# Conditioned channel mixing, then a top-two mixture-of-experts layer with residual

A Trainium2 kernel in raw Bass, and a series of changes to it. Each change is traced through the code, then its result is given.

The first block streams token tiles in groups of `G` = 4: the sync engine loads `xs`, the tensor engine multiplies by block-diagonal condition matrices, and the scalar engine copies the product to `ys` and stores it to `y_dram`. The transposed product is split into high and low parts for the gate matmuls, whose logits pass through `psG`, `LT` and `psR` to the vector engine, which picks two experts per token and derives slot addresses from the ranks. The gpsimd engine scatters token numbers into `table`, while stores and DRAM copies place `x` in `out`. The second block gathers rows tile by tile, multiplies them with split expert weights, and scatter-adds the halved relu results into `out`. Counting semaphores order all engines, and the loops are software-pipelined, so each engine works on different groups within one turn.

## The inputs

The reference program's inputs, by name, type and shape:

~~~text
x: float32 [64, 64, 1024]
itok_B_0_15: int32 [64]
L0_cond_weights: float32 [16, 64, 64]
L0_ffn_W_gate: float32 [1024, 8]
L0_ffn_b_gate: float32 [8]
L0_ffn_W_e: float32 [8, 1024, 1024]
L0_ffn_b_e: float32 [8, 1024]
~~~

## The kernel

This version passes the check below.

~~~python
from contextlib import ExitStack
import numpy as np
import concourse.bass as bass
from concourse import mybir
from concourse.alu_op_type import AluOpType as ALU
P = 128
F32, F32R, BF16 = mybir.dt.float32, mybir.dt.float32r, mybir.dt.bfloat16
I32, U32 = mybir.dt.int32, mybir.dt.uint32
ACTF = mybir.ActivationFunctionType
AX = mybir.AxisListType
BANK = 512
class Chain:
    def __init__(self, eng, sem):
        self.eng, self.sem, self.base, self.n = eng, sem, 0, 0
    def turn(self, base):
        self.base, self.n = base, 0
    def __call__(self, ins):
        self.n += 1
        ins.then_inc(self.sem, 1)
        self.eng.wait_ge(self.sem, self.base + self.n)
def build(nc, x, itok, cond_w, gate_w, gate_b, exp_w, exp_b, out, y_dram, table):
    B, C, D = x.shape
    NCOND = cond_w.shape[0]
    E, _, H = exp_w.shape
    TOK = B * C
    PAIR = P // C
    KD = D // P
    NH = H // BANK
    NTILE = TOK // P
    G = 4
    NG = NTILE // G
    STORED = NG - 3
    COPY = 2 * P
    TPE = TOK // P
    NT = 2 * TOK // P + E - 1
    NL = NT + 2
    COLS = E * TPE
    ACOLS = COLS + TPE + E
    RAW = 4
    HALF = RAW * H
    SURE = 2 * TOK // P
    x_rows = x.rearrange("b c t -> (b c) t")
    w_rows = exp_w.rearrange("e (k p) h -> (e k p) h", p=P)
    with ExitStack() as both:
        def sb(ctx, name, shape, dt=F32):
            return ctx.enter_context(nc.sbuf_tensor(name, shape, dt))
        def pb(ctx, name, shape, dt=F32):
            return ctx.enter_context(nc.psum_tensor(name, shape, dt))
        def sem(name):
            return both.enter_context(nc.semaphore(name))
        w_hi = sb(both, "w_hi", [P, 4 * HALF], F32R)
        w_lo = sb(both, "w_lo", [P, 4 * HALF], F32R)
        raw = sb(both, "raw", [P, RAW, H])
        rows = sb(both, "rows", [P, G, D])
        idx_g = sb(both, "idx_g", [P, 2], U32)
        ident = sb(both, "ident", [P, P])
        idx_all = sb(both, "idx_all", [P, ACOLS], U32)
        tile_e = sb(both, "tile_e", [1, NL], I32)
        tile_s = sb(both, "tile_s", [1, NL], I32)
        tiles_n = sb(both, "tiles_n", [1, 1], I32)
        tile_c = sb(both, "tile_c", [1, NL], I32)
        s_raw = [sem(f"s_raw{i}") for i in range(RAW)]
        s_dve = sem("s_dve")
        s_hi = sem("s_hi")
        s_split = sem("s_split")
        s_yg = [sem(f"s_yg{i}") for i in range(2)]
        s_ixg = sem("s_ixg")
        s_copy = sem("s_copy")
        s_sp = sem("s_sp")
        s_step = sem("s_step")
        def load_chunk(sp, row, k):
            sp.dma_start(raw[:, k % RAW, :], w_rows[bass.ds(row, P), :]).then_inc(s_raw[k % RAW], 16)
        def split_hi(act, h):
            for k in range(RAW):
                at = (h % 4) * HALF + k * H
                act.wait_ge(s_raw[k], h * 16 + 16)
                nc.scalar.copy(w_hi[:, bass.ds(at, H)], raw[:, k, :]).then_inc(s_hi, 1)
        def split_lo(dve, h):
            for k in range(RAW):
                at = (h % 4) * HALF + k * H
                dve.wait_ge(s_raw[k], h * 16 + 16)
                dve.wait_ge(s_hi, h * RAW + (k + 1))
                nc.vector.tensor_tensor(w_lo[:, bass.ds(at, H)], raw[:, k, :], w_hi[:, bass.ds(at, H)],
                                        ALU.subtract).then_inc(s_split, 1)
        def gather(pool, t, slot):
            c = pool.value_load(tile_c[0:1, bass.ds(t, 1)], min_val=0, max_val=ACOLS - 1)
            nc.gpsimd.tensor_copy(idx_g[:, slot:slot + 1], idx_all[:, bass.ds(c, 1)]).then_inc(s_ixg, 1)
            pool.wait_ge(s_ixg, t + 1)
            pool.sem_inc(s_step, 1)
            pool.indirect_dma_start(
                out=rows[:, slot, :], out_offset=None, in_=y_dram,
                in_offset=bass.IndirectOffsetOnAxis(ap=idx_g[:, slot:slot + 1], axis=0)
            ).then_inc(s_yg[slot], 16)
        with ExitStack() as ph:
            xs = rows
            ys = sb(ph, "ys", [P, G, D])
            bd = sb(ph, "bd", [P, G, P])
            cw = sb(ph, "cw", [P, NCOND, C])
            cond = sb(ph, "cond", [1, B], I32)
            wg = sb(ph, "wg", [P, KD, E])
            wg2 = sb(ph, "wg2", [P, KD, 2 * E], F32R)
            stack = sb(ph, "stack", [2 * E, E])
            LT = sb(ph, "LT", [2 * E, G * P])
            gb = sb(ph, "gb", [P, E])
            zero = raw[:, 0, :]
            warm = sb(ph, "warm", [1, 2])
            spare = raw[:, 1, 0:COLS].bitcast(U32)
            before = sb(ph, "before", [P, P], BF16)
            ones = sb(ph, "ones", [P, P], BF16)
            ones_f = sb(ph, "ones_f", [P, P])
            rev_i = sb(ph, "rev_i", [P, E], I32)
            rev = sb(ph, "rev", [P, E])
            it_i = sb(ph, "it_i", [1, NL], I32)
            it_f = sb(ph, "it_f", [1, NL])
            toks = sb(ph, "toks", [P, 2, G], U32)
            L = sb(ph, "L", [P, G, E])
            L2 = sb(ph, "L2", [P, G, E])
            eq = sb(ph, "eq", [P, G, E])
            top = sb(ph, "top", [P, G])
            w12 = sb(ph, "w12", [P, 2, G])
            oh = sb(ph, "oh", [P, 2, G, E])
            mask = sb(ph, "mask", [P, G, E], BF16)
            seen = sb(ph, "seen", [P, G + 1, E], BF16)
            picked = sb(ph, "picked", [P, 2, G, E])
            rank_f = sb(ph, "rank_f", [P, 2, G])
            rank = sb(ph, "rank", [P, 2, G], I32)
            rank_tile = sb(ph, "rank_tile", [P, 2, G], I32)
            rank_row = sb(ph, "rank_row", [P, 2, G], I32)
            col = sb(ph, "col", [P, 2, G])
            adr = sb(ph, "adr", [P, 2, 2, G], U32)
            cnt_f = sb(ph, "cnt_f", [1, E])
            cnt_i = sb(ph, "cnt_i", [1, E], I32)
            ntile_i = sb(ph, "ntile_i", [1, E], I32)
            ntile = sb(ph, "ntile", [1, E])
            base = sb(ph, "base", [1, E + 1])
            jump = sb(ph, "jump", [1, E])
            lists = cw[0:1, :, :].rearrange("p n c -> p (n c)")
            ge, gej = (lists[:, i * NL * (E - 1):(i + 1) * NL * (E - 1)].rearrange("p (t e) -> p t e", e=E - 1)
                       for i in range(2))
            sums = sb(ph, "sums", [1, 2, NL])
            halves = sb(ph, "halves", [1, NL])
            psY = [pb(ph, f"psY{i}", [P, D]) for i in range(2)]
            psT = pb(ph, "psT", [P, KD, P])
            psG = pb(ph, "psG", [P, BANK])
            psR = pb(ph, "psR", [P, BANK])
            ranks_at, sums_at = slice(0, G * E), slice(2 * G * E, 3 * G * E)
            def turned(w, g, s=None):
                at = w[:, bass.ds((g % 2) * (G * D) + 2 * HALF, G * D)].rearrange("p (k c) -> p k c", k=KD)
                return at if s is None else at[:, :, s * P:(s + 1) * P]
            s_xin = [sem(f"s_xin{i}") for i in range(G)]
            s_xout = [sem(f"s_xout{i}") for i in range(G)]
            s_yout = [sem(f"s_yout{i}") for i in range(G)]
            s_cw = sem("s_cw")
            s_gw = sem("s_gw")
            s_spare = sem("s_spare")
            s_const = sem("s_const")
            s_clr = sem("s_clr")
            s_bd0 = sem("s_bd0")
            s_bd = sem("s_bd")
            s_y = sem("s_y")
            s_yc = sem("s_yc")
            s_t = sem("s_t")
            s_thi = sem("s_thi")
            s_tc = sem("s_tc")
            s_gw2 = sem("s_gw2")
            s_g = sem("s_g")
            s_LT = sem("s_LT")
            s_u = sem("s_u")
            s_L = sem("s_L")
            s_mask = sem("s_mask")
            s_rank = sem("s_rank")
            s_rr = sem("s_rr")
            s_adr = sem("s_adr")
            s_sc = [sem(f"s_sc{i}") for i in range(2)]
            s_scd = sem("s_scd")
            s_tok = sem("s_tok")
            s_cnt = sem("s_cnt")
            s_list = sem("s_list")
            s_tab = sem("s_tab")
            with nc.Block() as block:
                @block.sync
                def _(sp):
                    def load(row, s):
                        sp.dma_start(xs[:, s, :], x_rows[bass.ds(row, P), :]).then_inc(s_xin[s], 16)
                    sp.dma_start(cond[:, :], itok).then_inc(s_cw, 16)
                    for i in range(PAIR):
                        sp.dma_start(cw[C * i:C * (i + 1), :, :],
                                     cond_w.rearrange("n c d -> c n d")).then_inc(s_cw, 16)
                    for s in range(G):
                        load(s * P, s)
                        if s == 0:
                            sp.dma_start(wg[:, :, :], gate_w.rearrange("(k p) e -> p k e", p=P)).then_inc(s_gw, 16)
                            sp.dma_start(gb[:, :], gate_b.partition_broadcast(P)).then_inc(s_gw, 16)
                    def turn(g, store):
                        for s in range(G + 2):
                            if s < G and store:
                                sp.wait_ge(s_xin[s], g * 16 + 16)
                                sp.dma_start(out[bass.ds((g * G + s) * P, P), :], xs[:, s, :]).then_inc(s_xout[s], 16)
                            r = s - 2
                            if r >= 0:
                                sp.wait_ge(s_y, (g * G + r + 1) + G)
                                if store:
                                    sp.wait_ge(s_xout[r], g * 16 + 16)
                                sp.sem_inc(s_sp, 1)
                                load(((g + 1) * G + r) * P, r)
                    with sp.Fori(0, STORED, 1) as g:
                        turn(g, True)
                    with sp.Fori(STORED, NG - 1, 1) as g:
                        turn(g, False)
                    sp.wait_ge(s_spare, 48)
                    for k in range(RAW):
                        load_chunk(sp, k * P, k)
                    first = STORED * G * P
                    copies = (TOK - first) // COPY
                    with sp.Fori(0, copies, 1) as i:
                        at = i * COPY + first
                        sp.dma_start(out[bass.ds(at, COPY), :], x_rows[bass.ds(at, COPY), :]).then_inc(s_copy, 16)
                        sp.wait_ge(s_copy, i * 16 + 16)
                        sp.sem_inc(s_sp, 1)
                    for k in range(RAW, KD):
                        sp.wait_ge(s_split, k - RAW + 1)
                        load_chunk(sp, k * P, k)
                    for s in range(G):
                        sp.wait_ge(s_xout[s], 16 * STORED)
                @block.gpsimd
                def _(pool):
                    own = Chain(pool, s_clr)
                    own(nc.gpsimd.memset(ident[:, :], 0.0))
                    nc.gpsimd.memset(ones[:, :], 1.0)
                    own(nc.gpsimd.memset(ones_f[:, :], 1.0))
                    nc.gpsimd.affine_select(out=ident[:, :], in_=ident[:, :], compare_op=ALU.not_equal, fill=1.0,
                                            base=0, pattern=[[-1, P]], channel_multiplier=1)
                    own(nc.gpsimd.affine_select(out=before[:, :], in_=ones_f[:, :], compare_op=ALU.is_gt, fill=0.0,
                                                base=0, pattern=[[1, P]], channel_multiplier=-1))
                    nc.gpsimd.iota(rev_i[:, :], pattern=[[-1, E]], base=E, channel_multiplier=0)
                    own(nc.gpsimd.iota(it_i[:, :], pattern=[[1, NL]], base=0, channel_multiplier=0))
                    pool.sem_inc(s_const, 1)
                    nc.gpsimd.iota(toks[:, :, :], pattern=[[G * P, 2], [P, G]], base=0, channel_multiplier=1)
                    nc.gpsimd.iota(spare, pattern=[[0, COLS]], base=TOK, channel_multiplier=1)
                    nc.gpsimd.iota(idx_all[:, :], pattern=[[0, ACOLS]], base=TOK, channel_multiplier=1)
                    own(nc.gpsimd.memset(zero, 0.0))
                    pool.sem_inc(s_scd, 2)
                    pool.dma_start(table.rearrange("(p c) o -> p (c o)", p=P), spare).then_inc(s_spare, 16)
                    pool.dma_start(y_dram[TOK:TOK + P, :], zero).then_inc(s_spare, 16)
                    pool.dma_start(out[TOK:TOK + P, :], zero).then_inc(s_spare, 16)
                    pool.wait_ge(s_spare, 48)
                    LAND = 16 * 2 * G
                    def turn(g, p, pairs):
                        pool.wait_ge(s_adr, g + 1)
                        pool.sem_inc(s_step, 1)
                        for r in range(2):
                            for s in range(G):
                                pool.indirect_dma_start(
                                    out=table, out_offset=bass.IndirectOffsetOnAxis(ap=adr[:, p, r, s:s + 1], axis=0),
                                    in_=toks[:, p, s:s + 1], in_offset=None).then_inc(s_sc[p], 16)
                        if pairs is not None:
                            pool.wait_ge(s_sc[1 - p], pairs * LAND)
                            pool.sem_inc(s_scd, 1)
                            nc.gpsimd.tensor_scalar(toks[:, 1 - p, :], toks[:, 1 - p, :], 2 * G * P, None,
                                                    ALU.add).then_inc(s_tok, 1)
                            pool.wait_ge(s_tok, g)
                    turn(0, 0, None)
                    turn(1, 1, 1)
                    with pool.Fori(1, NG // 2, 1) as i:
                        turn(i * 2, 0, i)
                        turn(i * 2 + 1, 1, i + 1)
                    pool.wait_ge(s_sc[1], NG // 2 * LAND)
                    pool.dma_start(idx_all[:, 0:COLS], table.rearrange("(p c) o -> p (c o)", p=P)).then_inc(s_tab, 16)
                    pool.wait_ge(s_tab, 16)
                    pool.wait_ge(s_list, 1)
                    pool.wait_ge(s_y, NTILE + G)
                    for s in range(G):
                        pool.wait_ge(s_xout[s], 16 * STORED)
                        pool.wait_ge(s_yout[s], 16 * NG)
                    for t in range(2):
                        gather(pool, t, t)
                @block.tensor
                def _(pe):
                    pe.sem_inc(s_y, G)
                    pe.sem_inc(s_g, 2)
                    def product(g, s):
                        n = g * G + s
                        pe.wait_ge(s_xin[s], g * 16 + 16)
                        pe.wait_ge(s_bd, (n + 1) * PAIR)
                        pe.wait_ge(s_yc, n + 1)
                        for h in range(D // BANK):
                            last = nc.tensor.matmul(psY[s % 2][:, h * BANK:(h + 1) * BANK], bd[:, s, :],
                                                    xs[:, s, h * BANK:(h + 1) * BANK], start=True, stop=True)
                        last.then_inc(s_y, 1)
                    def transposes(g, s):
                        n = g * G + s
                        pe.wait_ge(s_yc, n + 3)
                        for k in range(KD):
                            if k % (KD // 2) == 0:
                                pe.wait_ge(s_tc, n * 2 + (k // (KD // 2) + 1))
                            last = nc.tensor.transpose(psT[:, k, :], ys[:, s, k * P:(k + 1) * P], ident[:, :])
                            if k % (KD // 2) == KD // 2 - 1:
                                last.then_inc(s_t, 1)
                    def gate(g, part):
                        if part == 0:
                            pe.wait_ge(s_LT, g + 1)
                            pe.wait_ge(s_tc, (g * G + G + 1) * 2)
                        for k in range(part * (KD // 2), (part + 1) * (KD // 2)):
                            nc.tensor.matmul(psG[0:2 * E, :], wg2[:, k, :], turned(w_hi, g)[:, k, :],
                                             start=(k == 0), stop=False, skip_group_check=True)
                            last = nc.tensor.matmul(psG[0:E, :], wg2[:, k, 0:E], turned(w_lo, g)[:, k, :],
                                                    start=False, stop=(k == KD - 1), skip_group_check=True)
                        if part == 1:
                            last.then_inc(s_g, 1)
                    def unstack(g):
                        pe.wait_ge(s_LT, g + 2)
                        pe.wait_ge(s_rr, g + 1)
                        for s in range(G):
                            at = sums_at.start + s * E
                            last = nc.tensor.matmul(psR[:, at:at + E], LT[:, s * P:(s + 1) * P], stack[:, :],
                                                    start=True, stop=True)
                        last.then_inc(s_u, 1)
                    def ranks(g):
                        pe.wait_ge(s_mask, g + 1)
                        nc.tensor.matmul(psR[:, ranks_at], before[:, :], mask[:, :, :].rearrange("p g e -> p (g e)"),
                                         start=True, stop=False)
                        nc.tensor.matmul(psR[:, ranks_at], ones[:, :],
                                         seen[:, 0:G, :].rearrange("p g e -> p (g e)"),
                                         start=False, stop=True).then_inc(s_rank, 1)
                    def turn(g, first=False, second=False, last=False):
                        for s in range(G):
                            if not (last and s >= G - 2):
                                product(g + (s + 2) // G, (s + 2) % G)
                            if not (last and s == G - 1):
                                transposes(g + (s + 1) // G, (s + 1) % G)
                            if s in (0, 1) and not first:
                                gate(g - 1, s)
                            if s == 1 and not (first or second):
                                ranks(g - 2)
                            if s == 2 and not first:
                                unstack(g - 1)
                            if s == G - 1 and last:
                                ranks(g - 1)
                    product(0, 0)
                    product(0, 1)
                    pe.wait_ge(s_const, 1)
                    transposes(0, 0)
                    pe.wait_ge(s_gw2, 1)
                    turn(0, first=True)
                    turn(1, second=True)
                    with pe.Fori(2, NG - 1, 1) as g:
                        turn(g)
                    turn(NG - 1, last=True)
                    gate(NG - 1, 0)
                    gate(NG - 1, 1)
                    unstack(NG - 1)
                    ranks(NG - 1)
                    nc.tensor.matmul(psG[:, 0:E], ones[:, :], seen[:, G, :], start=True, stop=True).then_inc(s_cnt, 1)
                @block.scalar
                def _(act):
                    act.sem_inc(s_yc, 2)
                    act.sem_inc(s_LT, 1)
                    act.wait_ge(s_bd0, 1)
                    nc.scalar.activation(warm[:, :], warm[:, :], ACTF.Relu)
                    act.wait_ge(s_cw, 16 * (PAIR + 1))
                    act.wait_ge(s_bd0, 2)
                    regs = [act.alloc_register(f"cond{i}") for i in range(G * PAIR)]
                    def conditions(g):
                        act.load(regs, cond[0:1, bass.ds(g * (G * PAIR), G * PAIR)])
                    def diagonal(s):
                        for i in range(PAIR):
                            c = act.snap(regs[s * PAIR + i], min_val=0, max_val=NCOND - 1)
                            rows = slice(C * i, C * (i + 1))
                            nc.scalar.copy(bd[rows, s, C * i:C * (i + 1)],
                                           cw[rows, bass.ds(c, 1), :].rearrange("p o c -> p (o c)")).then_inc(s_bd, 1)
                    def high(g, s):
                        n = g * G + s
                        act.wait_ge(s_g, g + 1)
                        for b in range(2):
                            act.wait_ge(s_t, n * 2 + (b + 1))
                            ks = slice(b * (KD // 2), (b + 1) * (KD // 2))
                            nc.scalar.copy(turned(w_hi, g, s)[:, ks, :], psT[:, ks, :]).then_inc(s_thi, 1)
                    def logits_out(g):
                        act.wait_ge(s_g, g + 3)
                        nc.scalar.copy(LT[:, :], psG[0:2 * E, :]).then_inc(s_LT, 1)
                    def turn(g, first=False, last=False):
                        if not last:
                            conditions(g + 1)
                        for s in range(G):
                            n = g * G + s
                            act.wait_ge(s_y, n + 1 + G)
                            if not first:
                                act.wait_ge(s_yout[s], g * 16)
                            nc.scalar.copy(ys[:, s, :], psY[s % 2][:, :]).then_inc(s_yc, 1)
                            if not (first and s == 0):
                                high(g - (s == 0), (s - 1) % G)
                            act.wait_ge(s_yc, n + 3)
                            act.dma_start(y_dram[bass.ds(n * P, P), :], ys[:, s, :]).then_inc(s_yout[s], 16)
                            if s == G - 1 and not first:
                                logits_out(g - 1)
                            if not last:
                                diagonal(s)
                    conditions(0)
                    for s in range(G):
                        diagonal(s)
                    turn(0, first=True)
                    with act.Fori(1, NG - 1, 1) as g:
                        turn(g)
                    turn(NG - 1, last=True)
                    high(NG - 1, G - 1)
                    logits_out(NG - 1)
                    for h in range(2):
                        split_hi(act, h)
                    for s in range(G):
                        act.wait_ge(s_yout[s], 16 * NG)
                @block.vector
                def _(dve):
                    own = Chain(dve, s_dve)
                    V = nc.vector
                    V.memset(warm[:, :], 0.0).then_inc(s_bd0, 1)
                    V.memset(bd[:, :, :], 0.0).then_inc(s_bd0, 1)
                    dve.sem_inc(s_tc, 2)
                    dve.sem_inc(s_rr, 1)
                    own(V.memset(seen[:, :, :], 0.0))
                    dve.wait_ge(s_const, 1)
                    V.tensor_copy(it_f[:, :], it_i[:, :])
                    own(V.tensor_copy(rev[:, :], rev_i[:, :]))
                    dve.wait_ge(s_gw, 32)
                    GE = [P, G, E]
                    revb = rev[:, :].unsqueeze(1).to_broadcast(GE)
                    own(V.tensor_copy(wg2[:, :, 0:E], wg[:, :, :]))
                    own(V.tensor_tensor(wg2[:, :, E:2 * E], wg[:, :, :], wg2[:, :, 0:E], ALU.subtract))
                    own(V.tensor_tensor(stack[:, :], ident[0:2 * E, 0:E], ident[0:2 * E, E:2 * E], ALU.add))
                    dve.sem_inc(s_gw2, 1)
                    def low(g, s):
                        n = g * G + s
                        dve.wait_ge(s_g, g + 1)
                        for b in range(2):
                            ks = slice(b * (KD // 2), (b + 1) * (KD // 2))
                            dve.wait_ge(s_thi, n * 2 + (b + 1))
                            V.tensor_tensor(turned(w_lo, g, s)[:, ks, :], psT[:, ks, :],
                                            turned(w_hi, g, s)[:, ks, :], ALU.subtract).then_inc(s_tc, 1)
                    def logits(g):
                        dve.wait_ge(s_u, g + 1)
                        V.tensor_tensor(L[:, :, :], psR[:, sums_at].rearrange("p (g e) -> p g e", e=E),
                                        gb[:, :].unsqueeze(1).to_broadcast(GE), ALU.add).then_inc(s_L, 1)
                    def choose(g, r):
                        if r == 0:
                            dve.wait_ge(s_L, g + 1)
                        src = (L, L2)[r]
                        own(V.tensor_reduce(top[:, :], src[:, :, :], AX.X, ALU.max))
                        own(V.tensor_tensor(eq[:, :, :], src[:, :, :],
                                            top[:, :].unsqueeze(2).to_broadcast(GE), ALU.is_ge))
                        own(V.tensor_tensor(eq[:, :, :], eq[:, :, :], revb, ALU.mult))
                        own(V.tensor_reduce(w12[:, r, :], eq[:, :, :], AX.X, ALU.max))
                        own(V.tensor_tensor(oh[:, r, :, :], w12[:, r, :].unsqueeze(2).to_broadcast(GE), revb,
                                            ALU.is_equal))
                        if r == 0:
                            own(V.scalar_tensor_tensor(L2[:, :, :], oh[:, 0, :, :], -3.0e38, L[:, :, :],
                                                       ALU.mult, ALU.add))
                    def masks():
                        own(V.tensor_tensor(mask[:, :, :], oh[:, 0, :, :], oh[:, 1, :, :], ALU.add))
                        own(V.tensor_copy(seen[:, 0, :], seen[:, G, :]))
                        for s in range(G):
                            own(V.tensor_tensor(seen[:, s + 1, :], seen[:, s, :], mask[:, s, :], ALU.add))
                        dve.sem_inc(s_mask, 1)
                    def slots(g):
                        dve.wait_ge(s_rank, g + 1)
                        own(V.tensor_tensor(picked[:, :, :, :], oh[:, :, :, :],
                                            psR[:, ranks_at].rearrange("p (g e) -> p g e", e=E).unsqueeze(1)
                                            .to_broadcast([P, 2, G, E]), ALU.mult))
                        dve.sem_inc(s_rr, 1)
                        own(V.tensor_reduce(rank_f[:, :, :], picked[:, :, :, :], AX.X, ALU.add))
                        own(V.tensor_copy(rank[:, :, :], rank_f[:, :, :]))
                        V.tensor_scalar(rank_tile[:, :, :], rank[:, :, :], 7, None, ALU.logical_shift_right)
                        V.tensor_scalar(rank_row[:, :, :], rank[:, :, :], P - 1, None, ALU.bitwise_and)
                        own(V.tensor_scalar(col[:, :, :], w12[:, :, :], -TPE, E * TPE, ALU.mult, ALU.add))
                        own(V.tensor_tensor(col[:, :, :], col[:, :, :], rank_tile[:, :, :], ALU.add))
                        dve.wait_ge(s_scd, g + 1)
                        own(V.scalar_tensor_tensor(adr[:, bass.ds(g % 2, 1), :, :].rearrange("p o r s -> p (o r) s"),
                                                   rank_row[:, :, :], COLS, col[:, :, :],
                                                   ALU.mult, ALU.add))
                        dve.sem_inc(s_adr, 1)
                    def turn(g, second=False, last=False):
                        low(g, 1)
                        low(g, 2)
                        if not second:
                            slots(g - 2)
                        low(g, 3)
                        logits(g - 1)
                        choose(g - 1, 0)
                        if not last:
                            low(g + 1, 0)
                        choose(g - 1, 1)
                        masks()
                        if last:
                            slots(g - 1)
                    for s in range(G + 1):
                        low(s // G, s % G)
                    turn(1, second=True)
                    start = own.n
                    STEPS = 11 + 2 + G + 6
                    with dve.Fori(2, NG - 1, 1) as g:
                        own.turn((g - 2) * STEPS + start)
                        turn(g)
                        assert own.n == STEPS, own.n
                    own.turn((NG - 3) * STEPS + start)
                    turn(NG - 1, last=True)
                    logits(NG - 1)
                    choose(NG - 1, 0)
                    choose(NG - 1, 1)
                    masks()
                    slots(NG - 1)
                    dve.wait_ge(s_cnt, 1)
                    own(V.tensor_scalar(cnt_f[:, :], psG[0:1, 0:E], P - 1, None, ALU.add))
                    own(V.tensor_copy(cnt_i[:, :], cnt_f[:, :]))
                    own(V.tensor_scalar(ntile_i[:, :], cnt_i[:, :], 7, None, ALU.logical_shift_right))
                    V.tensor_copy(ntile[:, :], ntile_i[:, :])
                    own(V.memset(base[:, :], 0.0))
                    for e in range(1, E + 1):
                        own(V.tensor_tensor(base[:, e:e + 1], base[:, e - 1:e], ntile[:, e - 1:e], ALU.add))
                    V.tensor_copy(tiles_n[:, :], base[:, E:E + 1])
                    own(V.tensor_scalar(jump[:, :], ntile[:, :], -1.0, TPE, ALU.mult, ALU.add))
                    SH = [1, NL, E - 1]
                    own(V.tensor_tensor(ge[:, :, :], it_f[:, :].unsqueeze(2).to_broadcast(SH),
                                        base[:, 1:E].unsqueeze(1).to_broadcast(SH), ALU.is_ge))
                    own(V.tensor_tensor(gej[:, :, :], ge[:, :, :], jump[:, 0:E - 1].unsqueeze(1).to_broadcast(SH),
                                        ALU.mult))
                    own(V.tensor_reduce(sums[:, 0, :], ge[:, :, :], AX.X, ALU.add))
                    own(V.tensor_reduce(sums[:, 1, :], gej[:, :, :], AX.X, ALU.add))
                    V.tensor_copy(tile_e[:, :], sums[:, 0, :])
                    V.tensor_tensor(tile_c[:, :], sums[:, 1, :], it_f[:, :], ALU.add)
                    own(V.tensor_scalar(halves[:, :], sums[:, 0, :], 2.0, E, ALU.add, ALU.min))
                    own(V.tensor_scalar(tile_s[:, :], halves[:, :], 2.0, None, ALU.mult))
                    dve.sem_inc(s_list, 1)
                    for h in range(2):
                        split_lo(dve, h)
        with ExitStack() as ph:
            bias = sb(ph, "bias", [P, 2 * H])
            yg = rows[:, 0:2, :]
            a_hi = sb(ph, "a_hi", [P, 2, D], F32R)
            a_lo = sb(ph, "a_lo", [P, 2, D], F32R)
            o_sb = rows[:, 2:4, :]
            idx_s = sb(ph, "idx_s", [P, 2], U32)
            psT = [pb(ph, f"psT2{i}", [P, D]) for i in range(2)]
            psO = [pb(ph, f"psO{i}", [P, H]) for i in range(2)]
            s_bias = sem("s_bias")
            s_ixs = sem("s_ixs")
            s_tr = sem("s_tr")
            s_ahi = sem("s_ahi")
            s_alo = sem("s_alo")
            s_mm = sem("s_mm")
            s_bo = sem("s_bo")
            s_out = sem("s_out")
            s_add = sem("s_add")
            def always(t, do):
                do()
            def guard(eng):
                n = eng.value_load(tiles_n[0:1, 0:1], min_val=SURE, max_val=NT)
                def there(t, do):
                    with eng.If(n > t):
                        do()
                return there
            with nc.Block() as block:
                @block.sync
                def _(sp):
                    def load_bias(e):
                        sp.wait_ge(s_split, e * KD + 1)
                        sp.sem_inc(s_sp, 1)
                        sp.dma_start(bias[:, bass.ds((e % 2) * H, H)],
                                     exp_b[bass.ds(e, 1), :].rearrange("o h -> (o h)").partition_broadcast(P)
                                     ).then_inc(s_bias, 16)
                    load_bias(0)
                    for s in range(2):
                        sp.wait_ge(s_yg[s], 16)
                    with sp.Fori(1, E, 1) as e:
                        for k in range(KD):
                            sp.wait_ge(s_split, e * KD + (k - RAW + 1))
                            sp.sem_inc(s_sp, 1)
                            load_chunk(sp, e * D + k * P, k)
                        load_bias(e)
                    sp.wait_ge(s_bias, 16 * E)
                @block.gpsimd
                def _(pool):
                    def regather(t, slot):
                        pool.wait_ge(s_tr, t - 1)
                        gather(pool, t, slot)
                    def scatter(t, slot, first=False):
                        if not first:
                            pool.wait_ge(s_add, t * 16)
                        c = pool.value_load(tile_c[0:1, bass.ds(t, 1)], min_val=0, max_val=ACOLS - 1)
                        nc.gpsimd.tensor_copy(idx_s[:, slot:slot + 1], idx_all[:, bass.ds(c, 1)]).then_inc(s_ixs, 1)
                        pool.wait_ge(s_ixs, t + 1)
                        pool.wait_ge(s_out, t + 1)
                        pool.sem_inc(s_step, 1)
                        pool.indirect_dma_start(
                            out=out, out_offset=bass.IndirectOffsetOnAxis(ap=idx_s[:, slot:slot + 1], axis=0),
                            in_=o_sb[:, slot, :], in_offset=None, compute_op=ALU.add).then_inc(s_add, 16)
                    regather(2, 0)
                    scatter(0, 0, first=True)
                    with pool.Fori(0, (SURE - 4) // 2, 1) as i:
                        for j in range(2):
                            t = i * 2 + (j + 1)
                            regather(t + 2, (j + 1) % 2)
                            scatter(t, (j + 1) % 2)
                    there = guard(pool)
                    FROM = SURE - 3
                    with pool.Fori(0, (NT - FROM) // 2, 1) as i:
                        for j in range(2):
                            t = i * 2 + (FROM + j)
                            there(t + 2, lambda: regather(t + 2, (FROM + j) % 2))
                            there(t, lambda: scatter(t, (FROM + j) % 2))
                    pool.wait_ge(s_add, pool.value_load(tiles_n[0:1, 0:1], min_val=SURE, max_val=NT) * 16)
                def split_to(eng, reg, target, body):
                    with eng.While(lambda: eng.snap(reg) < target):
                        body(eng, eng.snap(reg))
                        eng.reg_add(reg, reg, 1)
                def tiles(eng, name, parts, finish, body):
                    reg = eng.alloc_register(name)
                    eng.reg_mov(reg, 2)
                    def needed(v):
                        e = eng.value_load(tile_e[0:1, bass.ds(v, 1)], min_val=0, max_val=E - 1)
                        split_to(eng, reg, eng.snap(e * 2 + 2), body)
                    def ahead(v):
                        t = eng.value_load(tile_s[0:1, bass.ds(v, 1)], min_val=0, max_val=2 * E)
                        with eng.If(eng.snap(reg) < t):
                            body(eng, eng.snap(reg))
                            eng.reg_add(reg, reg, 1)
                    parts(0, 0)
                    ahead(0)
                    def step(v, s, run, first=False):
                        run(v, lambda: parts(v, s))
                        run(v - 1, lambda: (needed(v - 1), finish(v - 1, (s + 1) % 2, first)))
                        run(v, lambda: ahead(v))
                    step(1, 1, always, first=True)
                    step(2, 0, always, first=True)
                    with eng.Fori(0, (SURE - 4) // 2, 1) as i:
                        for j in range(2):
                            step(i * 2 + (3 + j), (1 + j) % 2, always)
                    there = guard(eng)
                    FROM = SURE - 1
                    with eng.Fori(0, (NT - FROM) // 2, 1) as i:
                        for j in range(2):
                            step(i * 2 + (FROM + j), (FROM + j) % 2, there)
                    there(NT - 1, lambda: (needed(NT - 1), finish(NT - 1, (NT - 1) % 2, False)))
                    split_to(eng, reg, 2 * E, body)
                @block.tensor
                def _(pe):
                    pe.sem_inc(s_mm, 2)
                    def transposes(t, s):
                        pe.wait_ge(s_yg[s], (t // 2) * 16 + 16)
                        pe.wait_ge(s_alo, t + 1)
                        for k in range(KD):
                            last = nc.tensor.transpose(psT[s][:, k * P:(k + 1) * P], yg[:, s, k * P:(k + 1) * P],
                                                       ident[:, :])
                        last.then_inc(s_tr, 1)
                    def products(t, s):
                        e = pe.value_load(tile_e[0:1, bass.ds(t, 1)], min_val=0, max_val=E - 1)
                        slot = pe.snap((e % 2) * (2 * HALF))
                        pe.wait_ge(s_alo, t + 3)
                        pe.wait_ge(s_split, (e + 1) * KD)
                        pe.wait_ge(s_bo, t + 1)
                        for k in range(KD):
                            for a, ws in ((a_hi, (w_hi, w_lo)), (a_lo, (w_hi,))):
                                for w in ws:
                                    for h in range(NH):
                                        last = nc.tensor.matmul(
                                            psO[s][:, h * BANK:(h + 1) * BANK], a[:, s, k * P:(k + 1) * P],
                                            w[:, bass.ds(slot + (k * H + h * BANK), BANK)],
                                            start=(k == 0 and a is a_hi and w is w_hi),
                                            stop=(k == KD - 1 and a is a_lo))
                        last.then_inc(s_mm, 1)
                    def step(t, s, run):
                        run(t + 1, lambda: transposes(t + 1, (s + 1) % 2))
                        run(t, lambda: products(t, s))
                    transposes(0, 0)
                    with pe.Fori(0, (SURE - 2) // 2, 1) as i:
                        for j in range(2):
                            step(i * 2 + j, j, always)
                    there = guard(pe)
                    FROM = SURE - 2
                    with pe.Fori(0, (NT - 1 - FROM) // 2, 1) as i:
                        for j in range(2):
                            step(i * 2 + (FROM + j), (FROM + j) % 2, there)
                    there(NT - 1, lambda: products(NT - 1, (NT - 1) % 2))
                @block.scalar
                def _(act):
                    def parts(t, s):
                        act.wait_ge(s_tr, t + 1)
                        act.wait_ge(s_mm, t + 1)
                        nc.scalar.copy(a_hi[:, s, :], psT[s][:, :]).then_inc(s_ahi, 1)
                    def finish(t, s, first):
                        act.wait_ge(s_bo, t + 3)
                        nc.scalar.activation(o_sb[:, s, :], o_sb[:, s, :], ACTF.Relu, scale=0.5).then_inc(s_out, 1)
                    tiles(act, "split_a", parts, finish, split_hi)
                @block.vector
                def _(dve):
                    dve.sem_inc(s_alo, 2)
                    dve.sem_inc(s_bo, 2)
                    def parts(t, s):
                        dve.wait_ge(s_ahi, t + 1)
                        dve.wait_ge(s_mm, t + 1)
                        nc.vector.tensor_tensor(a_lo[:, s, :], psT[s][:, :], a_hi[:, s, :],
                                                ALU.subtract).then_inc(s_alo, 1)
                    def finish(t, s, first):
                        e = dve.value_load(tile_e[0:1, bass.ds(t, 1)], min_val=0, max_val=E - 1)
                        dve.wait_ge(s_bias, e * 16 + 16)
                        dve.wait_ge(s_mm, t + 3)
                        if not first:
                            dve.wait_ge(s_add, (t - 1) * 16)
                        nc.vector.tensor_tensor(o_sb[:, s, :], psO[s][:, :], bias[:, bass.ds((e % 2) * H, H)],
                                                ALU.add).then_inc(s_bo, 1)
                    tiles(dve, "split_v", parts, finish, split_lo)
_INS = ["x", "itok_B_0_15", "L0_cond_weights", "L0_ffn_W_gate", "L0_ffn_b_gate", "L0_ffn_W_e", "L0_ffn_b_e"]
def kernel(**inputs):
    import numpy as _np
    import concourse.bacc as _bacc
    from concourse import mybir as _mybir
    from concourse.bass_utils import run_bass_kernel_spmd as _run
    nc = _bacc.Bacc("TRN2", target_bir_lowering=False, num_devices=1)
    arrays, aps = {}, []
    for name in _INS:
        a = _np.ascontiguousarray(inputs[name])
        if name == "itok_B_0_15":
            a = a.reshape(1, -1)
        arrays[f"in_{name}"] = a
        aps.append(nc.dram_tensor(f"in_{name}", a.shape, _mybir.dt.from_np(a.dtype), kind="ExternalInput").ap())
    batches, channels, features = arrays["in_x"].shape
    experts = arrays["in_L0_ffn_W_e"].shape[0]
    tokens = batches * channels
    out = nc.dram_tensor("out", (tokens + P, features), F32, kind="ExternalOutput").ap()
    y_dram = nc.dram_tensor("y_rows", (tokens + P, features), F32).ap()
    table = nc.dram_tensor("slot_table", (experts * tokens, 1), U32).ap()
    build(nc, *aps, out, y_dram, table)
    r = _run(nc, [arrays], core_ids=[0])
    return r.results[0]["out"][:tokens].reshape(batches, channels, features)
~~~

## The check

Each version is built for the chip and then run in the instruction-level simulator with its race detector on. The run must end, and the outputs must be finite and agree with the reference within bounds. A version can fail by a data race (a PSUM bank conflict among them), a semaphore race, a deadlock, NaN or inf, wrong values, a read of memory that it has not written, or a refusal by the build. The simulator fills memory that was never written with NaN and refuses most reads of bytes that still belong to an earlier tile.

## Change 1, to the kernel above

~~~diff
--- before.py
+++ after.py
@@ -309,7 +309,6 @@
                             last.then_inc(s_g, 1)
                     def unstack(g):
                         pe.wait_ge(s_LT, g + 2)
-                        pe.wait_ge(s_rr, g + 1)
                         for s in range(G):
                             at = sums_at.start + s * E
                             last = nc.tensor.matmul(psR[:, at:at + E], LT[:, s * P:(s + 1) * P], stack[:, :],
@@ -354,7 +353,6 @@
                 @block.scalar
                 def _(act):
                     act.sem_inc(s_yc, 2)
-                    act.sem_inc(s_LT, 1)
                     act.wait_ge(s_bd0, 1)
                     nc.scalar.activation(warm[:, :], warm[:, :], ACTF.Relu)
                     act.wait_ge(s_cw, 16 * (PAIR + 1))
@@ -375,9 +373,6 @@
                             act.wait_ge(s_t, n * 2 + (b + 1))
                             ks = slice(b * (KD // 2), (b + 1) * (KD // 2))
                             nc.scalar.copy(turned(w_hi, g, s)[:, ks, :], psT[:, ks, :]).then_inc(s_thi, 1)
-                    def logits_out(g):
-                        act.wait_ge(s_g, g + 3)
-                        nc.scalar.copy(LT[:, :], psG[0:2 * E, :]).then_inc(s_LT, 1)
                     def turn(g, first=False, last=False):
                         if not last:
                             conditions(g + 1)
@@ -387,12 +382,10 @@
                             if not first:
                                 act.wait_ge(s_yout[s], g * 16)
                             nc.scalar.copy(ys[:, s, :], psY[s % 2][:, :]).then_inc(s_yc, 1)
+                            act.wait_ge(s_yc, n + 3)
+                            act.dma_start(y_dram[bass.ds(n * P, P), :], ys[:, s, :]).then_inc(s_yout[s], 16)
                             if not (first and s == 0):
                                 high(g - (s == 0), (s - 1) % G)
-                            act.wait_ge(s_yc, n + 3)
-                            act.dma_start(y_dram[bass.ds(n * P, P), :], ys[:, s, :]).then_inc(s_yout[s], 16)
-                            if s == G - 1 and not first:
-                                logits_out(g - 1)
                             if not last:
                                 diagonal(s)
                     conditions(0)
@@ -403,7 +396,6 @@
                         turn(g)
                     turn(NG - 1, last=True)
                     high(NG - 1, G - 1)
-                    logits_out(NG - 1)
                     for h in range(2):
                         split_hi(act, h)
                     for s in range(G):
@@ -415,7 +407,7 @@
                     V.memset(warm[:, :], 0.0).then_inc(s_bd0, 1)
                     V.memset(bd[:, :, :], 0.0).then_inc(s_bd0, 1)
                     dve.sem_inc(s_tc, 2)
-                    dve.sem_inc(s_rr, 1)
+                    dve.sem_inc(s_LT, 1)
                     own(V.memset(seen[:, :, :], 0.0))
                     dve.wait_ge(s_const, 1)
                     V.tensor_copy(it_f[:, :], it_i[:, :])
@@ -435,6 +427,9 @@
                             dve.wait_ge(s_thi, n * 2 + (b + 1))
                             V.tensor_tensor(turned(w_lo, g, s)[:, ks, :], psT[:, ks, :],
                                             turned(w_hi, g, s)[:, ks, :], ALU.subtract).then_inc(s_tc, 1)
+                    def untangle(g):
+                        dve.wait_ge(s_g, g + 3)
+                        V.tensor_copy(LT[:, :], psG[0:2 * E, :]).then_inc(s_LT, 1)
                     def logits(g):
                         dve.wait_ge(s_u, g + 1)
                         V.tensor_tensor(L[:, :, :], psR[:, sums_at].rearrange("p (g e) -> p g e", e=E),
@@ -464,7 +459,6 @@
                         own(V.tensor_tensor(picked[:, :, :, :], oh[:, :, :, :],
                                             psR[:, ranks_at].rearrange("p (g e) -> p g e", e=E).unsqueeze(1)
                                             .to_broadcast([P, 2, G, E]), ALU.mult))
-                        dve.sem_inc(s_rr, 1)
                         own(V.tensor_reduce(rank_f[:, :, :], picked[:, :, :, :], AX.X, ALU.add))
                         own(V.tensor_copy(rank[:, :, :], rank_f[:, :, :]))
                         V.tensor_scalar(rank_tile[:, :, :], rank[:, :, :], 7, None, ALU.logical_shift_right)
@@ -481,6 +475,7 @@
                         low(g, 2)
                         if not second:
                             slots(g - 2)
+                        untangle(g - 1)
                         low(g, 3)
                         logits(g - 1)
                         choose(g - 1, 0)
@@ -501,6 +496,7 @@
                         assert own.n == STEPS, own.n
                     own.turn((NG - 3) * STEPS + start)
                     turn(NG - 1, last=True)
+                    untangle(NG - 1)
                     logits(NG - 1)
                     choose(NG - 1, 0)
                     choose(NG - 1, 1)
~~~

The copy of `psG` into `LT`, with the initial `s_LT` credit, moves from the scalar to the vector engine as `untangle`, the `s_rr` wait and increments go, and each `y_dram` store is issued before `high`. Two things are to be checked: whether `s_LT` orders `unstack`'s writes to `psR` after the `slots` read of the ranks, and whether `untangle` overwrites `LT` only after `unstack` has read it.

`slots(g - 2)` reads `psR[:, ranks_at]` in the vector engine's `turn(g)`, through `own`, which waits for its completion on `s_dve`. `untangle(g - 1)` stands behind it. `s_LT` starts at 1, so `untangle(g - 1)` raises it to g + 1, exactly what `unstack(g - 1)` awaits. At the end `slots(NG - 2)` closes the last turn and `untangle(NG - 1)` follows. `s_LT` therefore orders the write behind the read.

`untangle(g)` writes `LT` after `s_g` >= g + 3, a count that `gate(g, 1)` raises in the tensor engine's turn g + 1, or behind the last turn for g = NG - 1. `unstack(g - 1)` is issued in turn g. Matmuls complete in program order by the Trainium skill's page "TensorE: Matmul & The Clock Gate", so its reads of `LT` are over.

`gate(g + 1, 0)` waits for `s_LT` >= g + 2, so `psG` is rewritten after the copy. `gate(g - 1, 1)` precedes `ranks(g - 2)`, so `untangle(g - 1)` waits on nothing later than `slots(g - 2)` did. The `y_dram` store still waits for `s_yc` >= n + 3, the count of its own copy.

Verdict: it passes the check.

Result: the version passed the check.

## Change 2, to the kernel above

This one passes the check and is taken as given; some later changes start from it.

~~~diff
--- before.py
+++ after.py
@@ -29,8 +29,7 @@
     NTILE = TOK // P
     G = 4
     NG = NTILE // G
-    STORED = NG - 3
-    COPY = 2 * P
+    STORED = 2
     TPE = TOK // P
     NT = 2 * TOK // P + E - 1
     NL = NT + 2
@@ -191,37 +190,38 @@
                         if s == 0:
                             sp.dma_start(wg[:, :, :], gate_w.rearrange("(k p) e -> p k e", p=P)).then_inc(s_gw, 16)
                             sp.dma_start(gb[:, :], gate_b.partition_broadcast(P)).then_inc(s_gw, 16)
-                    def turn(g, store):
+                    def turn(g):
                         for s in range(G + 2):
-                            if s < G and store:
+                            if s < STORED:
                                 sp.wait_ge(s_xin[s], g * 16 + 16)
                                 sp.dma_start(out[bass.ds((g * G + s) * P, P), :], xs[:, s, :]).then_inc(s_xout[s], 16)
                             r = s - 2
                             if r >= 0:
                                 sp.wait_ge(s_y, (g * G + r + 1) + G)
-                                if store:
+                                if r < STORED:
                                     sp.wait_ge(s_xout[r], g * 16 + 16)
                                 sp.sem_inc(s_sp, 1)
                                 load(((g + 1) * G + r) * P, r)
-                    with sp.Fori(0, STORED, 1) as g:
-                        turn(g, True)
-                    with sp.Fori(STORED, NG - 1, 1) as g:
-                        turn(g, False)
+                    with sp.Fori(0, NG - 1, 1) as g:
+                        turn(g)
+                    for s in range(STORED):
+                        sp.wait_ge(s_xin[s], NG * 16)
+                        sp.dma_start(out[((NG - 1) * G + s) * P:((NG - 1) * G + s + 1) * P, :],
+                                     xs[:, s, :]).then_inc(s_xout[s], 16)
                     sp.wait_ge(s_spare, 48)
                     for k in range(RAW):
                         load_chunk(sp, k * P, k)
-                    first = STORED * G * P
-                    copies = (TOK - first) // COPY
-                    with sp.Fori(0, copies, 1) as i:
-                        at = i * COPY + first
-                        sp.dma_start(out[bass.ds(at, COPY), :], x_rows[bass.ds(at, COPY), :]).then_inc(s_copy, 16)
+                    with sp.Fori(0, NG, 1) as i:
+                        at = i * (G * P) + STORED * P
+                        rest = (G - STORED) * P
+                        sp.dma_start(out[bass.ds(at, rest), :], x_rows[bass.ds(at, rest), :]).then_inc(s_copy, 16)
                         sp.wait_ge(s_copy, i * 16 + 16)
                         sp.sem_inc(s_sp, 1)
                     for k in range(RAW, KD):
                         sp.wait_ge(s_split, k - RAW + 1)
                         load_chunk(sp, k * P, k)
-                    for s in range(G):
-                        sp.wait_ge(s_xout[s], 16 * STORED)
+                    for s in range(STORED):
+                        sp.wait_ge(s_xout[s], 16 * NG)
                 @block.gpsimd
                 def _(pool):
                     own = Chain(pool, s_clr)
@@ -270,7 +270,8 @@
                     pool.wait_ge(s_list, 1)
                     pool.wait_ge(s_y, NTILE + G)
                     for s in range(G):
-                        pool.wait_ge(s_xout[s], 16 * STORED)
+                        if s < STORED:
+                            pool.wait_ge(s_xout[s], 16 * NG)
                         pool.wait_ge(s_yout[s], 16 * NG)
                     for t in range(2):
                         gather(pool, t, t)
@@ -330,12 +331,10 @@
                                 transposes(g + (s + 1) // G, (s + 1) % G)
                             if s in (0, 1) and not first:
                                 gate(g - 1, s)
-                            if s == 1 and not (first or second):
+                            if s == 0 and not (first or second):
                                 ranks(g - 2)
                             if s == 2 and not first:
                                 unstack(g - 1)
-                            if s == G - 1 and last:
-                                ranks(g - 1)
                     product(0, 0)
                     product(0, 1)
                     pe.wait_ge(s_const, 1)
@@ -348,6 +347,7 @@
                     turn(NG - 1, last=True)
                     gate(NG - 1, 0)
                     gate(NG - 1, 1)
+                    ranks(NG - 2)
                     unstack(NG - 1)
                     ranks(NG - 1)
                     nc.tensor.matmul(psG[:, 0:E], ones[:, :], seen[:, G, :], start=True, stop=True).then_inc(s_cnt, 1)
@@ -478,9 +478,9 @@
                         dve.sem_inc(s_adr, 1)
                     def turn(g, second=False, last=False):
                         low(g, 1)
-                        low(g, 2)
                         if not second:
                             slots(g - 2)
+                        low(g, 2)
                         low(g, 3)
                         logits(g - 1)
                         choose(g - 1, 0)
~~~

## Change 3, on top of change 2

~~~diff
--- before.py
+++ after.py
@@ -64,7 +64,7 @@
         s_split = sem("s_split")
         s_yg = [sem(f"s_yg{i}") for i in range(2)]
         s_ixg = sem("s_ixg")
-        s_copy = sem("s_copy")
+        s_copy = [sem(f"s_copy{i}") for i in range(2)]
         s_sp = sem("s_sp")
         s_step = sem("s_step")
         def load_chunk(sp, row, k):
@@ -211,12 +211,19 @@
                     sp.wait_ge(s_spare, 48)
                     for k in range(RAW):
                         load_chunk(sp, k * P, k)
-                    with sp.Fori(0, NG, 1) as i:
-                        at = i * (G * P) + STORED * P
+                    def copy_rest(i, j):
                         rest = (G - STORED) * P
-                        sp.dma_start(out[bass.ds(at, rest), :], x_rows[bass.ds(at, rest), :]).then_inc(s_copy, 16)
-                        sp.wait_ge(s_copy, i * 16 + 16)
-                        sp.sem_inc(s_sp, 1)
+                        at = bass.ds(i * (G * P) + STORED * P, rest)
+                        sp.dma_start(out[at, :], x_rows[at, :]).then_inc(s_copy[j], 16)
+                    copy_rest(0, 0)
+                    copy_rest(1, 1)
+                    with sp.Fori(1, NG // 2, 1) as i:
+                        for j in range(2):
+                            sp.wait_ge(s_copy[j], i * 16)
+                            sp.sem_inc(s_sp, 1)
+                            copy_rest(i * 2 + j, j)
+                    for j in range(2):
+                        sp.wait_ge(s_copy[j], NG // 2 * 16)
                     for k in range(RAW, KD):
                         sp.wait_ge(s_split, k - RAW + 1)
                         load_chunk(sp, k * P, k)
~~~

The DRAM-to-DRAM copies of the remaining rows are issued two at a time, each on its own semaphore of the pair `s_copy`, instead of one after another. Two things are to be checked: whether each `s_copy[j]` wait covers all copies issued so far on that semaphore, and whether the row ranges of `copy_rest` cover every group once with all of them landed before the scatters add into `out`.

`copy_rest(0, 0)` and `copy_rest(1, 1)` put one copy on each semaphore. At loop index i the wait `sp.wait_ge(s_copy[j], i * 16)` precedes `copy_rest(i * 2 + j, j)`. By then exactly i copies have been issued on `s_copy[j]`, so the wait asks for all of them in full. Only one copy per semaphore is ever in flight, and increments of two copies cannot mix. The closing wait for `NG // 2 * 16` matches the `NG // 2` copies issued on each.

The group index runs 0, 1, then 2i and 2i + 1 for i from 1 to `NG // 2 - 1`. That is 0 to NG - 1 once each for an even NG, which the paired turns of gpsimd also require. Copy i takes rows 512i + 256 to 512i + 511, disjoint from the stored tiles and from every other copy.

The sync engine passes the closing waits before it issues `load_bias(0)`. `finish` on the vector engine waits for `s_bias`, the scalar `finish` for `s_bo`, and `scatter` for `s_out`, so every add into `out` comes after all copies have landed.

Verdict: it passes the check.

Result: the version passed the check.

## Change 4, on top of change 3

~~~diff
--- before.py
+++ after.py
@@ -354,7 +354,6 @@
                     turn(NG - 1, last=True)
                     gate(NG - 1, 0)
                     gate(NG - 1, 1)
-                    ranks(NG - 2)
                     unstack(NG - 1)
                     ranks(NG - 1)
                     nc.tensor.matmul(psG[:, 0:E], ones[:, :], seen[:, G, :], start=True, stop=True).then_inc(s_cnt, 1)
@@ -485,9 +484,9 @@
                         dve.sem_inc(s_adr, 1)
                     def turn(g, second=False, last=False):
                         low(g, 1)
+                        low(g, 2)
                         if not second:
                             slots(g - 2)
-                        low(g, 2)
                         low(g, 3)
                         logits(g - 1)
                         choose(g - 1, 0)
~~~

The call `ranks(NG - 2)` after the tensor engine's last gate is removed, and the vector engine's `slots(g - 2)` moves back behind `low(g, 2)`. Two things are to be checked: whether `low(g, 2)` can finish without waiting on `slots(g - 2)`, and whether `s_rank` reaches the count that `slots(NG - 2)` waits for before `unstack(NG - 1)` waits on `s_rr`.

`low(g, 2)` needs `transposes(g, 2)`, issued at step 1 of the tensor engine's turn g. That call waits on `s_tc` for `low(g, 1)`, which comes first in the vector turn. The `ranks(g - 2)` ahead of it, at step 0, waits for `s_mask` >= g - 1, raised in the previous vector turn. The first tensor wait that depends on `slots(g - 2)` is the one on `s_rr` in `unstack(g - 1)`, at step 2. So `low(g, 2)` finishes without `slots(g - 2)`.

The turns call `ranks(0)` to `ranks(NG - 3)`, which leaves `s_rank` at NG - 2. After the last gates the tensor engine now goes straight to `unstack(NG - 1)`, which waits for `s_rr` >= NG. `s_rr` starts at 1 and has gained one from each of `slots(0)` to `slots(NG - 3)`, so it is NG - 1.

The missing increment belongs to `slots(NG - 2)`, which waits for `s_rank` >= NG - 1. The only `ranks` call left, `ranks(NG - 1)`, stands behind `unstack(NG - 1)`. Each engine waits for the other, and the kernel deadlocks.

Verdict: it deadlocks.

Result: the version deadlocked.

~~~text
DeadlockException: Deadlock detected!
simulate(): machine quiescent with 32 timeline(s) still parked — deadlock:
  core 0 I-1458: parked on SemWait { wait: SyncWait { sync_type: semaphore, id: 100, ant_name: Some("s_raw0"), wait_mode: sem_ge_imm, wait_value: Some(32), wait_reg: None }, receive_overhead_ns: 8 }
  core 0 I-1460: parked on DeviceAcquire { device: Engine { engine: Activation, component: WAIT_STAGE }, role: OTHER, parts: DeviceParts { mask: 65535, mode: 0 } }
  core 0 I-1462: parked on DeviceAcquire { device: Engine { engine: Activation, component: WAIT_STAGE }, role: OTHER, parts: DeviceParts { mask: 65535, mode: 0 } }
  core 0 I-1464: parked on DeviceAcquire { device: Engine { engine: Activation, component: WAIT_STAGE }, role: OTHER, parts: DeviceParts { mask: 65535, mode: 0 } }
[cut]
~~~

## Change 5, on top of change 1

~~~diff
--- before.py
+++ after.py
@@ -169,7 +169,6 @@
             s_L = sem("s_L")
             s_mask = sem("s_mask")
             s_rank = sem("s_rank")
-            s_rr = sem("s_rr")
             s_adr = sem("s_adr")
             s_sc = [sem(f"s_sc{i}") for i in range(2)]
             s_scd = sem("s_scd")
@@ -353,6 +352,7 @@
                 @block.scalar
                 def _(act):
                     act.sem_inc(s_yc, 2)
+                    act.sem_inc(s_LT, 1)
                     act.wait_ge(s_bd0, 1)
                     nc.scalar.activation(warm[:, :], warm[:, :], ACTF.Relu)
                     act.wait_ge(s_cw, 16 * (PAIR + 1))
~~~

The declaration of `s_rr` is removed, and the scalar engine increments `s_LT` by one at its start, beside the vector engine's own increment. Two things are to be checked: whether no wait or increment still names `s_rr`, and whether the `s_LT` counts awaited by `gate` and `unstack` are reached only once the matching `untangle` has copied `psG` into `LT`.

In the version it starts from, the tensor wait on `s_rr`, the vector credit and the increment in `slots` are already gone. The removed declaration was the last line with that name, so nothing refers to it.

Both credits now put `s_LT` at 2 before any `untangle`. `gate(0, 0)` asks for 1, and `gate(1, 0)` is still held by its `s_tc` wait on `low(1, 3)`, which follows `untangle(0)`. But `unstack(0)`, at step 2 of the tensor engine's turn 1, waits for `s_LT` >= 2 and passes on the credits alone. The latest vector work that the tensor engine has waited for is `low(1, 2)`, through `transposes(1, 3)`, and that stands before `untangle(0)`. So the first matmul of `unstack(0)` reads `LT` while the vector copy into `LT` is unordered with it: a data race.

A second fault follows: `unstack(g - 1)` now passes after `untangle(g - 2)`, ahead of the `psR` read in `slots(g - 2)`. It first matters in turn 2, after the race on `LT`.

Verdict: it fails with a data race.

Result: the version failed with a data race.

~~~text
RaceCondition: Single-core race (core 0)
READ(LT) without proper synchronization with prior op WRITE(LT) which is DVE instruction #23, but this READ is only synchronized with DVE instructions through #22.
Prior Instruction I-1584 : DVE TensorCopy wait:S[s_g]>=3 out=[dt.float32@LT_set:[[512, 16], [1, 512]]] in=[dt.float32@psG_set:[[512, 16], [1, 512]]]  update:S[s_LT]++1
Current Instruction I-642 :  PE Matmult wait:S[s_LT]>=2 out=[dt.float32@psR_set+64:[[512, 128], [1, 8]]] in=[dt.float32@stack_set:[[8, 16], [1, 8]], dt.float32@LT_set:[[512, 16], [1, 128]]] start_tensor_calc=True stop_tensor_calc=True tile_size=(32, 128) tile_position=(0, 0) 
~~~

## Change 6, on top of change 2

~~~diff
--- before.py
+++ after.py
@@ -347,7 +347,6 @@
                     turn(NG - 1, last=True)
                     gate(NG - 1, 0)
                     gate(NG - 1, 1)
-                    ranks(NG - 2)
                     unstack(NG - 1)
                     ranks(NG - 1)
                     nc.tensor.matmul(psG[:, 0:E], ones[:, :], seen[:, G, :], start=True, stop=True).then_inc(s_cnt, 1)
@@ -478,9 +477,9 @@
                         dve.sem_inc(s_adr, 1)
                     def turn(g, second=False, last=False):
                         low(g, 1)
+                        low(g, 2)
                         if not second:
                             slots(g - 2)
-                        low(g, 2)
                         low(g, 3)
                         logits(g - 1)
                         choose(g - 1, 0)
~~~

The tensor engine's closing `ranks(NG - 2)` is dropped, and in the vector engine's turn `low(g, 2)` again precedes `slots(g - 2)`. Two things are to be checked: whether the tensor engine issues `ranks` for every group whose `slots` waits on `s_rank`, and whether the transposes that `low(g, 2)` reads are issued ahead of any tensor-engine wait that depends on `slots(g - 2)`.

The vector engine calls `slots` for groups 0 to NG - 1, and `slots(g)` waits for `s_rank` >= g + 1. On the tensor engine, turns 2 to NG - 1 call `ranks(0)` to `ranks(NG - 3)`, and the closing lines call only `ranks(NG - 1)`. No call is left for group NG - 2. After the last turn `s_rank` is NG - 2, while `slots(NG - 2)` waits for NG - 1.

`transposes(g, 2)` stands at step 1 of the tensor turn and needs `low(g, 1)` through `s_tc`. Ahead of it stands `ranks(g - 2)`, which needs only `s_mask` from the previous vector turn. The wait on `s_rr`, which does depend on `slots(g - 2)`, comes at step 2. The second place holds.

The first closes a circle. The vector engine stops in `slots(NG - 2)`. The next possible increment of `s_rank` is in `ranks(NG - 1)`, behind `unstack(NG - 1)`. That call waits for `s_rr` >= NG, but the initial 1 and `slots(0)` to `slots(NG - 3)` give NG - 1, and the missing one lies behind `slots(NG - 2)`. Neither engine can move.

Verdict: it deadlocks.

Result: the version deadlocked.

~~~text
DeadlockException: Deadlock detected!
simulate(): machine quiescent with 32 timeline(s) still parked — deadlock:
  core 0 I-1441: parked on SemWait { wait: SyncWait { sync_type: semaphore, id: 100, ant_name: Some("s_raw0"), wait_mode: sem_ge_imm, wait_value: Some(32), wait_reg: None }, receive_overhead_ns: 8 }
  core 0 I-1443: parked on DeviceAcquire { device: Engine { engine: Activation, component: WAIT_STAGE }, role: OTHER, parts: DeviceParts { mask: 65535, mode: 0 } }
  core 0 I-1445: parked on DeviceAcquire { device: Engine { engine: Activation, component: WAIT_STAGE }, role: OTHER, parts: DeviceParts { mask: 65535, mode: 0 } }
  core 0 I-1447: parked on DeviceAcquire { device: Engine { engine: Activation, component: WAIT_STAGE }, role: OTHER, parts: DeviceParts { mask: 65535, mode: 0 } }
[cut]
~~~

## Change 7, to the kernel above

~~~diff
--- before.py
+++ after.py
@@ -270,7 +270,8 @@
                     pool.wait_ge(s_list, 1)
                     pool.wait_ge(s_y, NTILE + G)
                     for s in range(G):
-                        pool.wait_ge(s_xout[s], 16 * STORED)
+                        if s < STORED:
+                            pool.wait_ge(s_xout[s], 16 * NG)
                         pool.wait_ge(s_yout[s], 16 * NG)
                     for t in range(2):
                         gather(pool, t, t)
~~~

Before the first two gathers, the gpsimd engine now waits for `16 * NG` on `s_xout[s]` where `s < STORED`, in place of `16 * STORED` for every `s`. Two things are to be checked: whether the stores issued by the sync engine bring each awaited `s_xout[s]` to `16 * NG`, and whether every store reading a slot of `rows` has finished before `gather` writes that slot.

The kernel sets `STORED = NG - 3`. `s_xout[s]` is raised only by the store in the sync engine's `turn`, under `if s < G and store`. `sp.Fori(0, STORED, 1)` calls `turn(g, True)`, while the later loop calls `turn(g, False)`. Each slot thus gets NG - 3 stores, and `s_xout[s]` ends at 16 * (NG - 3). The remaining rows of `out` are copied DRAM to DRAM and count on `s_copy`. The new wait asks for `16 * NG`, which is 48 more than the stores can give. In this kernel `STORED` is a number of groups, so the test `s < STORED` does not keep slot 0 out.

`gather` writes slots 0 and 1 of `rows`, the same buffer as `xs`. The stores reading a slot have all landed at 16 * (NG - 3), and the `product` reads are covered by `s_y`. No write could therefore come too early, but it never comes at all.

The gpsimd engine stops at the wait for `s_xout[0]`, with no increment left in any program. It issues neither gather, so `s_yg` stays at 0, and the sync and tensor waits on `s_yg` in the second block cannot be met either: a deadlock.

Verdict: it deadlocks.

Result: the version deadlocked.

~~~text
DeadlockException: Deadlock detected!
simulate(): machine quiescent with 5 timeline(s) still parked — deadlock:
  The program has branches, so an instruction said to be still to come may never run.
  Core 0: PL is stuck at I-442 (EventSemaphore, just after kernel.py:268): s_xout0 (Sem117) is 80 and must be >= 128. Everything found on this core that adds to it has run; SP I-79 (DMACopy, kernel.py:198) is the last in program order.
  Core 0: ACT is stuck at I-2115 (EventSemaphore): barrier_Pool_Activation_PE_DVE_SP_release (Sem97) is 0 and must be >= 1. PL I-2124 (EventSemaphore, just before kernel.py:86) would add 4, but comes 23 instructions after I-442, where PL is stuck; 1 more instruction would add to it.
[cut]
~~~
